# A change to a kernel

A Trainium2 kernel in raw Bass. Each change is traced through the code before it is run; then its result is given, and at the end why.

## The inputs

From the reference program:

~~~python
kernel_name = 'mk_gnn_ffn_d1_gnn_r8_20da40'
~~~

The reference program's inputs, by name, type and shape:

~~~text
x: float32 [1250, 512]
src: int32 [20000]
dst: int32 [20000]
edge_weight1: float32 [20000, 1]
L0_gnn_eps: float32 [4]
L0_gnn_We: float32 [4, 1, 512]
L0_gnn_be: float32 [4, 512]
L0_gnn_W1: float32 [4, 512, 512]
L0_gnn_b1: float32 [4, 512]
L0_gnn_gamma: float32 [4, 512]
L0_gnn_beta: float32 [4, 512]
L0_gnn_W2: float32 [4, 512, 512]
L0_gnn_b2: float32 [4, 512]
L0_ffn_gate_w: float32 [64, 512]
L0_ffn_w1: float32 [64, 512, 256]
L0_ffn_w3: float32 [64, 512, 256]
L0_ffn_w2: float32 [64, 256, 512]
L0_ffn_sw1: float32 [512, 512]
L0_ffn_sw3: float32 [512, 512]
L0_ffn_sw2: float32 [512, 512]
~~~

## The kernel

This version passes the check below. Parts that the changes do not touch are left out, as marked.

~~~python
import concourse.bass as bass
from concourse import mybir
from contextlib import ExitStack
F32, BF16 = mybir.dt.float32, mybir.dt.bfloat16
I32, U32 = mybir.dt.int32, mybir.dt.uint32
ALU = mybir.AluOpType
ACT = mybir.ActivationFunctionType
AX = mybir.AxisListType
P = 128
N, D, E, L = 1250, 512, 20000, 4
NT = -(-N // P)
NP = NT * P
LAST = N - (NT - 1) * P
KC = D // P
EP = 125
EC = E // EP
BN_EPS = LN_EPS = 1e-5
HB = NT // 2
HALF_MAX = (E - 1) // P + 1 + HB - 1
MAIN = [-(-E * HB * P // N // P) + HB // 2 + 1 + 3, -(-E * (N - HB * P) // N // P) + HB // 2 + 3]
MT = sum(MAIN)
RING = 8
assert MT % RING == 0
PARTS = [0, P, 3 * P, 6 * P, NP]
PRE = 2 * RING
BODY = 2 * KC * RING
assert PRE + BODY <= MAIN[1]
OVER = [HALF_MAX - m for m in MAIN]
OV0 = [MT + RING, MT + RING + OVER[0]]
COLS = MT + RING + sum(OVER)
B_AT = 1024
FULL = -(-E // P)
RROWS = FULL + 1
PADP = 32
PADS = RROWS * P - E
assert PADS % PADP == 0
NX, KX, HX = 64, 2, 256
CAP = 1024
SCALE = 2.5
XOVER = (N * KX - 1) // P
XT = NX + XOVER
XC = HX // P
WR = 4
EARLY = 4
REC = 4
class Chain:
    def __init__(self, engine, sem):
        self.engine, self.sem, self.base, self.n = engine, sem, 0, 0
    def __call__(self, instruction):
        self.mark(instruction)
        self.wait()
    def mark(self, instruction):
        instruction.then_inc(self.sem, 1)
        self.n += 1
    def count(self):
        return self.base + self.n
    def wait(self):
        self.engine.wait_ge(self.sem, self.count())
    def enter(self, i, per):
        self.before, self.per = self.base + self.n, per
        self.base, self.n = self.before + i * per, 0
    def leave(self, rounds):
        assert self.n == self.per, (self.n, self.per)
        self.base, self.n = self.before + rounds * self.per, 0
def at_least(engine, sem, value):
    if not isinstance(value, int) or value > 0:
        engine.wait_ge(sem, value)
def build(nc, x, src, dst, ew, eps, We, be, W1, b1, gamma, beta, W2, b2,
          gate_w, xw1, xw3, xw2, sw1, sw3, sw2, out, scratch):
    xb_dram, rec_dram, xn_dram, tok_dram, y_dram = scratch
    with ExitStack() as ctx:
        def sb(name, shape, dt=F32):
            return ctx.enter_context(nc.sbuf_tensor(name, shape, dt))
        def sem(name):
            return ctx.enter_context(nc.semaphore(name))
# ... lines 76 to 103 left out
        srcE, ewE, slotF, slotT, slotI, recE, memb, cumu = inside(
            turned, [(EP, (EC,), t) for t in (I32, F32, F32, F32, U32)]
            + [(EP, (EC, REC), F32), (EP, (NT + 1, EC), F32), (EP, (NT, EC), F32)])
        vrow, brow, tmpc, padrec = inside(
            hidden_, [(P, (COLS,), F32)] * 3 + [(PADP, (PADS // PADP, REC), F32)])
        dstE, buckI, buckE = inside(rows, [(EP, (EC + 1,), t) for t in (I32, I32, F32)])
# ... lines 110 to 123 left out
        prior = sb("prior", [EP, NT])
# ... lines 125 to 131 left out
        TS = sb("TS", [P, NT])
        Dd = sb("Dd", [P, NT + 1])
        DD = sb("DD", [P, NT])
        bankI = sb("bankI", [P, COLS], I32)
        NCH = -(-COLS // P)
        rowsel = sb("rowsel", [P, NCH], U32)
# ... lines 138 to 169 left out
        flagI = sb("flagI", [1, 2], I32)
        gw = sb("gw", [NX, D])
        gT = sb("gT", [P, KC, NX])
        valid = sb("valid", [P, 1])
        m8 = sb("m8", [P, NT, 8])
        i8 = sb("i8", [P, NT, 8], U32)
        i8f = sb("i8f", [P, NT, 8])
        cntx = sb("cntx", [P, NX])
        ovn = sb("ovn", [P, NX])
        ovnI = sb("ovnI", [P, NX], I32)
        ovs = sb("ovs", [P, NX])
        b128 = sb("b128", [P, NX])
        bdif = sb("bdif", [P, NX])
        sel = sb("sel", [P, KX, NT])
        selp = sb("selp", [P, KX, NT])
        selI = sb("selI", [P, KX, NT], I32)
        hiI = sb("hiI", [P, KX, NT], I32)
        slotx = sb("slotx", [P, KX, NT], U32)
        tabx = sb("tabx", [P, KX, NT], U32)
        tokid = sb("tokid", [P, NT], I32)
        tokT = sb("tokT", [P, XT], I32)
        ztab = sb("ztab", [P, XT], I32)
        sgm = sb("sgm", [P, NT, KX])
        gden = sb("gden", [P, NT])
        gate = sb("gate", [P, KX, NT])
        eovF = sb("eovF", [P, XOVER])
        eovI = sb("eovI", [P, XOVER], I32)
        nov = sb("nov", [P, 1], I32)
        shsig = sb("shsig", [P, 2, 320])
        w13 = sb("w13", [P, WR, KC, 2, HX])
        w2e = sb("w2e", [P, WR, XC, D])
        icur = sb("icur", [P, WR], I32)
        xe = ring[:, 0:WR, :]
        ps = ctx.enter_context(nc.psum_tensor("ps", [P, 8, D], F32))
        s_idle = sem("idle")
        s_const = sem("constants")
        s_colid = sem("column_numbers")
        s_zro = sem("zero_bf16")
        s_ldx = sem("x_loaded")
        s_ldd = sem("destinations_loaded")
        s_lde = sem("edges_loaded")
        s_padm = sem("pad_records_made")
        s_rec = sem("records_made")
        s_recw = sem("records_stored")
        s_slot = sem("slots_known")
        s_rot = sem("row_totals_known")
        s_cntp = sem("counts_summed")
        s_uns = sem("order_known")
        s_rsel = sem("row_numbers_ready")
        s_pc = sem("pool_constants")
        s_c4 = sem("pool_copies")
        s_gen = sem("dve_slots_chain")
        s_scat = sem("records_scattered")
        s_rowg = sem("record_rows_gathered")
        s_plane = sem("record_planes_turned")
        s_idx = sem("sources_ready")
        s_brow = sem("buckets_and_banks")
        s_tab = sem("tile_tables_ready")
        s_dve = sem("dve_chain")
        s_act = sem("act_chain")
        s_res = sem("residual_added")
        s_ln = sem("layernorm_sums")
        s_lnq = sem("layernorm_roots")
        s_lwe = sem("We_loaded")
        s_lw1 = sem("W1_loaded")
        s_lw2 = sem("W2_b2_loaded")
        s_lbe = sem("be_loaded")
        s_ldv = sem("vectors_loaded")
        s_vt = sem("vectors_turned")
        s_vec = sem("layer_vectors_ready")
        s_sg = sem("staged")
        s_st = sem("x_be_stored")
        s_first = sem("first_indices")
        s_g = [sem(f"gathered{k}") for k in range(RING)]
        s_y = sem("messages_summed")
        s_m = sem("messages_ready")
        s_free = sem("ring_slots_free")
        s_zero = sem("acc_zeroed")
        s_hin = sem("aggregate_read")
        s_tr = sem("bank_filled")
        s_ra = sem("bank_read_by_act")
        s_rd = sem("bank_read_by_dve")
        s_var = sem("bn_variance")
        s_root = sem("bn_root")
        s_bn = sem("bn_ready")
        s_gt = sem("hidden_ready")
        s_xs = sem("x_relu")
        s_og = [sem(f"over_gathered{h}") for h in range(2)]
        s_oi = [sem(f"over_index{h}") for h in range(2)]
        s_oy = [sem(f"over_summed{h}") for h in range(2)]
        s_om = [sem(f"over_message{h}") for h in range(2)]
        s_ou = [sem(f"over_used{h}") for h in range(2)]
        s_gw = sem("gate_loaded")
        s_gt4 = sem("gate_turned")
        s_gT = sem("gate_ready")
        s_ztab = sem("token_table_zero")
        s_ztw = sem("token_table_cleared")
        s_swl = sem("shared_weights_loaded")
        s_xn0 = sem("x_normed")
        s_xn = sem("tokens_normed")
        s_xnw = sem("tokens_stored")
        s_tr2 = sem("tokens_turned")
        s_ra2 = sem("turned_tokens_read")
        s_lg = sem("logits")
        s_gat = sem("top_scores")
        s_sgm = sem("top_sigmoids")
        s_run = sem("expert_members")
        s_pos = sem("expert_ranks")
        s_tabx = sem("token_slots")
        s_scx = sem("tokens_scattered")
        s_tok = sem("token_table_loaded")
        s_xrt = sem("expert_tables_ready")
        s_sp = sem("shared_products")
# ... lines 283 to 313 left out
        def hold(engine, s, value):
            engine.wait_ge(s, value)
            engine.sem_inc(s_idle, 1)
        def halves(l):
            return [(h, sum(MAIN[:h]), MAIN[h] // RING, MAIN[h] % RING) for h in range(2)]
        block = ctx.enter_context(nc.Block())
        @block.sync
        def _(sp):
            xr = x[0:(NT - 1) * P, :].rearrange("(t p) d -> p t d", p=P)
            sp.dma_start(dstE[:, 0:EC], dst.rearrange("(p c) -> p c", p=EP)).then_inc(s_ldd, 16)
            sp.wait_ge(s_const, 1)
            sp.dma_start(dstE[0:EP - 1, EC:EC + 1], dst.rearrange("(p c) -> p c", p=EP)[1:EP, 0:1],
                         allow_slow_non_contiguous=True).then_inc(s_ldd, 16)
            sp.dma_start(srcE[:, :], src.rearrange("(p c) -> p c", p=EP)).then_inc(s_lde, 16)
            sp.dma_start(ewE[:, :], ew.rearrange("(p c) o -> p (c o)", p=EP)).then_inc(s_lde, 16)
            sp.wait_ge(s_const, 2)
            sp.dma_start(hin[:, 0:NT - 1, :], xr).then_inc(s_ldx, 16)
            sp.dma_start(hin[0:LAST, NT - 1, :], x[(NT - 1) * P:N, :]).then_inc(s_ldx, 16)
# ... lines 332 to 345 left out
            def load_expert(e, k, done):
                sp.dma_start(w13[:, k, :, 0, :], xw1[bass.ds(e, 1), :, :].rearrange("o (p k) n -> (o p) k n", k=KC)).then_inc(done, 16)
                sp.dma_start(w13[:, k, :, 1, :], xw3[bass.ds(e, 1), :, :].rearrange("o (p k) n -> (o p) k n", k=KC)).then_inc(done, 16)
                sp.dma_start(w2e[:, k, :, :], xw2[bass.ds(e, 1), :, :].rearrange("o (p k) n -> (o p) k n", k=XC)).then_inc(done, 16)
# ... lines 350 to 381 left out
            def store_y(j, k):
                at_least(sp, s_yc, j + 1)
                sp.dma_start(y_dram[bass.ds(j * P, P), :], ysb[:, k, :]).then_inc(s_ys[k], 16)
            def expert_traffic(j, k):
                sp.wait_ge(s_g2, j - WR + 1)
                load_expert(j, k, s_w[k])
                if not isinstance(j, int) or j > WR:
                    store_y(j - WR - 1, (k - 1) % WR)
# ... lines 390 to 400 left out
                def traffic(o):
                    at_least(sp, s_va, o * 3)
                    e = sp.value_load(eovI[0:1, bass.ds(o, 1)], min_val=0, max_val=NX - 1)
                    load_expert(e, 0, s_vw)
                    sp.wait_ge(s_va, o * 3 + 3)
                    sp.dma_start(y_dram[bass.ds((o + NX) * P, P), :], ysb[:, 0, :]).then_inc(s_vs, 16)
                traffic(0)
                with sp.Fori(1, XOVER) as o:
                    traffic(o)
            for t in range(NT):
                sp.wait_ge(s_fa, t + 1)
                n = min(P, N - t * P)
                sp.dma_start(out[t * P:t * P + n, :], xs[0:n, t, :]).then_inc(s_out, 16)
            sp.wait_ge(s_out, 16 * NT)
        @block.gpsimd
        def _(pool):
            nc.gpsimd.memset(dstE[:, EC:EC + 1], 1 << 20).then_inc(s_const, 1)
            nc.gpsimd.memset(hin[:, NT - 1, :], 0.0).then_inc(s_const, 1)
            nc.gpsimd.memset(padrec[:, :, :], 0.0).then_inc(s_pc, 1)
            nc.gpsimd.memset(recE[:, :, 3], 0.0).then_inc(s_rec, 1)
            nc.gpsimd.memset(ones[:, :], 1.0).then_inc(s_pc, 1)
            nc.gpsimd.memset(ident[:, :], 0.0).then_inc(s_pc, 1)
            pool.wait_ge(s_pc, 3)
            nc.gpsimd.memset(padrec[:, :, 1], 65536.0).then_inc(s_padm, 1)
            nc.gpsimd.iota(colid[:, :], [[P, NCH]], base=0, channel_multiplier=1,
                           allow_small_or_imprecise_dtypes=True).then_inc(s_colid, 1)
            nc.gpsimd.affine_select(out=below[:, :], in_=ones[:, :], compare_op=ALU.is_gt, fill=0.0, base=0,
                                    pattern=[[1, P]], channel_multiplier=-1).then_inc(s_const, 1)
            nc.gpsimd.affine_select(out=ident[:, :], in_=ident[:, :], compare_op=ALU.not_equal, fill=1.0, base=0,
                                    pattern=[[-1, P]], channel_multiplier=1).then_inc(s_const, 1)
            nc.gpsimd.iota(lane[:, :], [[1, P]], base=0, channel_multiplier=0,
                           allow_small_or_imprecise_dtypes=True).then_inc(s_const, 1)
            for a, n, v in ((0, MAIN[0], 0), (MAIN[0], MAIN[1], B_AT), (MT, RING, 0),
                            (OV0[0], OVER[0], MAIN[0]), (OV0[1], OVER[1], B_AT + MAIN[1])):
                nc.gpsimd.iota(vrow[:, a:a + n], [[1, n]], base=v, channel_multiplier=0,
                               allow_small_or_imprecise_dtypes=True).then_inc(s_const, 1)
            nc.gpsimd.affine_select(out=valid[:, :], in_=ones[:, 0:1], compare_op=ALU.is_gt, fill=0.0, base=LAST,
                                    pattern=[[0, 1]], channel_multiplier=-1).then_inc(s_const, 1)
            nc.gpsimd.iota(tokid[:, :], [[P, NT]], base=0, channel_multiplier=1).then_inc(s_const, 1)
            pool.wait_ge(s_uns, 1)
            pool.wait_ge(s_recw, 32)
            recs = rec_dram.rearrange("r (e c) -> (r e) c", c=REC)
            unsorted = pool.value_load(unsI[0:1, 0:1], min_val=0, max_val=E)
            def scatter(i):
                nc.gpsimd.tensor_copy(rec4[:, :, :], recE[:, bass.ds(i * 4, 4), :]).then_inc(s_c4, 1)
                nc.gpsimd.tensor_copy(idx4[:, :], slotI[:, bass.ds(i * 4, 4)]).then_inc(s_c4, 1)
                hold(pool, s_c4, i * 2 + 2)
                for k in range(4):
                    pool.indirect_dma_start(recs, bass.IndirectOffsetOnAxis(ap=idx4[:, k:k + 1], axis=0),
                                            rec4[:, k, :], None).then_inc(s_scat, 16)
            with pool.If(unsorted > 0):
                pool.wait_ge(s_slot, 1)
                scatter(0)
                with pool.Fori(1, EC // 4) as i:
                    hold(pool, s_scat, 64 * i)
                    scatter(i)
                pool.wait_ge(s_scat, 64 * (EC // 4))
            pool.wait_ge(s_rsel, 1)
            pool.wait_ge(s_const, 12)
            for c in range(NCH):
                n = min(P, COLS - c * P)
                pool.indirect_dma_start(ring[0:n, c, :], None, rec_dram,
                                        bass.IndirectOffsetOnAxis(ap=rowsel[0:n, c:c + 1], axis=0)).then_inc(s_rowg, 16)
            nc.gpsimd.tensor_scalar(brow[:, :], vrow[:, :], 0.0, -1.0, ALU.mult, ALU.add).then_inc(s_brow, 1)
            for b in range(NT):
                pool.wait_ge(s_brow, b * 2 + 1)
                nc.gpsimd.tensor_scalar(tmpc[:, :], vrow[:, :], TS[:, b:b + 1], None, ALU.is_ge).then_inc(s_brow, 1)
                pool.wait_ge(s_brow, b * 2 + 2)
                nc.gpsimd.tensor_tensor(brow[:, :], brow[:, :], tmpc[:, :], ALU.add).then_inc(s_brow, 1)
            pool.wait_ge(s_brow, NT * 2 + 1)
            nc.gpsimd.tensor_scalar(tmpc[:, :], vrow[:, :], float(B_AT), float(-HB), ALU.is_ge, ALU.mult).then_inc(s_brow, 1)
            pool.wait_ge(s_brow, NT * 2 + 2)
            nc.gpsimd.tensor_tensor(tmpc[:, :], tmpc[:, :], brow[:, :], ALU.add).then_inc(s_brow, 1)
            pool.wait_ge(s_brow, NT * 2 + 3)
            nc.gpsimd.tensor_copy(bankI[:, :], tmpc[:, :]).then_inc(s_brow, 1)
            needed = [pool.value_load(flagI[0:1, h:h + 1], min_val=0, max_val=HALF_MAX) for h in range(2)]
            with pool.Fori(0, L) as l:
                hold(pool, s_st, (l + 1) * NT * 16)
                def gather(t, k):
                    hold(pool, s_free, l * MT + t + 1)
                    pool.indirect_dma_start(ring[:, k, :], None, xb_dram,
                                            bass.IndirectOffsetOnAxis(ap=cur[:, k:k + 1], axis=0)).then_inc(s_g[k], 16)
                for h, first, groups, rest in halves(l):
                    with pool.Fori(0, groups) as g:
                        for k in range(RING):
                            gather(first + g * RING + k, (first + k) % RING)
                    for k in range(rest):
                        gather(first + groups * RING + k, (first + k) % RING)
                    with pool.If(needed[h] > MAIN[h]):
                        with pool.Fori(0, OVER[h]) as o:
                            hold(pool, s_ou[h], l * OVER[h] + o + 1)
                            nc.gpsimd.tensor_copy(ovi[:, :], idxT[:, bass.ds(o + OV0[h], 1)]).then_inc(s_oi[h], 1)
                            hold(pool, s_oi[h], l * OVER[h] + o + 1)
                            pool.indirect_dma_start(ovx[:, :], None, xb_dram,
                                                    bass.IndirectOffsetOnAxis(ap=ovi[:, :], axis=0)).then_inc(s_og[h], 16)
            pool.wait_ge(s_const, 12)
            pool.wait_ge(s_ztw, 16)
            pool.wait_ge(s_tabx, 1)
            for k in range(KX):
                for t in range(NT):
                    n = min(P, N - t * P)
                    pool.indirect_dma_start(tok_dram, bass.IndirectOffsetOnAxis(ap=tabx[0:n, k, t:t + 1], axis=0),
                                            tokid[0:n, t:t + 1], None).then_inc(s_scx, 16)
            pool.wait_ge(s_tok, 16)
            pool.wait_ge(s_xnw, 16 * NT)
            def tokens(g, k):
                if not isinstance(g, int):
                    hold(pool, s_tx, (g - 1) * WR + k + 1)
                nc.gpsimd.tensor_copy(icur[:, k:k + 1], tokT[:, bass.ds(g * WR + k, 1)]).then_inc(s_ic, 1)
                hold(pool, s_ic, g * WR + k + 1)
                pool.indirect_dma_start(xe[:, k, :], None, xn_dram,
                                        bass.IndirectOffsetOnAxis(ap=icur[:, k:k + 1], axis=0)).then_inc(s_xg[k], 16)
            for k in range(WR):
                tokens(0, k)
            with pool.Fori(1, NX // WR) as g:
                for k in range(WR):
                    tokens(g, k)
            pool.wait_ge(s_xrt, 1)
            over = pool.value_load(nov[0:1, 0:1], min_val=0, max_val=XOVER)
            with pool.If(over > 0):
                pool.wait_ge(s_tx, NX)
                def over_tokens(o):
                    if not isinstance(o, int):
                        hold(pool, s_vp, o * 4)
                    nc.gpsimd.tensor_copy(icur[:, 0:1], tokT[:, bass.ds(o + NX, 1)]).then_inc(s_vi, 1)
                    hold(pool, s_vi, o + 1)
                    pool.indirect_dma_start(xe[:, 0, :], None, xn_dram,
                                            bass.IndirectOffsetOnAxis(ap=icur[:, 0:1], axis=0)).then_inc(s_vg, 16)
                over_tokens(0)
                with pool.Fori(1, XOVER) as o:
                    over_tokens(o)
# ... lines 532 to 542 left out
        def _(act):
# ... lines 544 to 561 left out
            with act.Fori(0, L) as l:
                def message(t, k):
                    act.wait_ge(s_y, (l * MT + t + 1) * 2)
                    nc.scalar.activation(ring[:, k, :], ring[:, k, :], ACT.Relu).then_inc(s_m, 1)
                    nc.scalar.copy(cur[:, k:k + 1], idxT[:, bass.ds(t + RING, 1)]).then_inc(s_m, 1)
                def turned_in(t, bank):
                    act.wait_ge(s_tr, l * 36 + (t if t < HB else t - HB + 13) + 1)
                    nc.scalar.copy(hinT[:, :, t * P:(t + 1) * P],
                                   ps[:, bank, :].rearrange("p (k n) -> p k n", k=KC)).then_inc(s_ra, 1)
                def product(h, q, c, bank):
                    act.wait_ge(s_tr, l * 36 + h * 13 + HB + q * KC + c + 1)
                    nc.scalar.activation(h1T[:, c, bass.ds(q * 320 + h * HB * P, 320)], ps[:, bank, 0:320], ACT.Identity,
                                         bias=vec[:, 0, c:c + 1]).then_inc(s_ra, 1)
                with act.Fori(0, MAIN[0] // RING) as g:
# ... lines 576 to 579 left out
                def overflow(h):
                    with act.If(needed[h] > MAIN[h]):
                        with act.Fori(0, OVER[h]) as o:
                            act.wait_ge(s_oy[h], (l * OVER[h] + o + 1) * 2)
                            nc.scalar.activation(ovx[:, :], ovx[:, :], ACT.Relu).then_inc(s_om[h], 1)
                overflow(0)
                hold(act, s_vec, l + 1)
                for t in range(PRE):
                    message(MAIN[0] + t, (MAIN[0] + t) % RING)
                    if t % RING == RING - 1:
                        for b in range(3) if t < RING else range(3, HB):
                            turned_in(b, 5 + b % 3)
                with act.Fori(0, 2) as q:
# ... lines 593 to 598 left out
                overflow(1)
                for b in range(HB):
                    turned_in(HB + b, 5 + (13 + b) % 3)
                for q in range(2):
                    for c in range(KC):
                        product(1, q, c, 5 + (13 + HB + q * KC + c) % 3)
                act.wait_ge(s_var, 1 + l + 1)
                nc.scalar.activation(bsq[:, :], bve[:, :], ACT.Sqrt).then_inc(s_root, 1)
# ... lines 607 to 628 left out
            def turned(j, k):
                act.wait_ge(s_tx, j + 1)
                at_least(act, s_g1, j - 1)
                nc.scalar.copy(xeT[:, k % 2, :, :].rearrange("p k n -> p (k n)"), ps[:, k % 2, :]).then_inc(s_xt, 1)
            def sigmoid(j, k):
                act.wait_ge(s_g1, j + 1)
                at_least(act, s_hh, j - 1)
                nc.scalar.activation(sg[:, k % 2, :], ps[:, 2 + k % 2, 0:HX], ACT.Sigmoid).then_inc(s_sig, 1)
            def result(j, k, turn):
                act.wait_ge(s_g2, j + 1)
                at_least(act, s_ys[k], turn * 16)
                nc.scalar.copy(ysb[:, k, :], ps[:, 6 + k % 2, :]).then_inc(s_yc, 1)
            def step(g, k):
                j = g * WR + k
                static = isinstance(j, int)
                if not static or j < NX:
                    sigmoid(j, k)
                if not static or j + 1 < NX:
                    turned(j + 1, (k + 1) % WR)
                if not static or j >= 1:
                    result(j - 1, (k - 1) % WR, g + (k - 1) // WR)
# ... lines 650 to 661 left out
                def over_act(o):
                    act.wait_ge(s_vp, o * 4 + 1)
                    nc.scalar.copy(xeT[:, 0, :, :].rearrange("p k n -> p (k n)"), ps[:, 0, :]).then_inc(s_va, 1)
                    act.wait_ge(s_vp, o * 4 + 2)
                    nc.scalar.activation(sg[:, 0, :], ps[:, 2, 0:HX], ACT.Sigmoid).then_inc(s_va, 1)
                    act.wait_ge(s_vp, o * 4 + 4)
                    at_least(act, s_vs, o * 16)
                    nc.scalar.copy(ysb[:, 0, :], ps[:, 6, :]).then_inc(s_va, 1)
# ... lines 670 to 673 left out
        def _(dve):
            chain = Chain(dve, s_dve)
            V = nc.vector
            def rsqrt_step():
                chain(V.reciprocal(t1[:, :], t1[:, :]))
                chain(V.tensor_tensor(t2[:, :], t1[:, :], t1[:, :], ALU.mult))
                chain(V.tensor_tensor(t2[:, :], t2[:, :], t0[:, :], ALU.mult))
                chain(V.tensor_scalar(t2[:, :], t2[:, :], -0.5, 1.5, ALU.mult, ALU.add))
                chain(V.tensor_tensor(t1[:, :], t1[:, :], t2[:, :], ALU.mult))
# ... lines 683 to 689 left out
            shift = 0
            for a, v in ((MAIN[0], B_AT), (MT, 0), (OV0[0], MAIN[0]), (OV0[1], B_AT + MAIN[1])):
                chain(V.tensor_scalar(tcol[:, :], colid[:, :], float(a), float(v - a - shift), ALU.is_ge, ALU.mult))
                chain(V.tensor_tensor(vcol[:, :], vcol[:, :], tcol[:, :], ALU.add))
                shift = v - a
# ... lines 695 to 697 left out
            for b in range(NT):
                chain.mark(V.tensor_scalar(memb[:, b, :], buckE[:, 0:EC], float(b), None, ALU.is_equal))
            chain(V.tensor_tensor(memb[:, NT, :], buckE[:, 0:EC], buckE[:, 1:EC + 1], ALU.is_gt))
            V.tensor_reduce(rowtot[:, :], memb[:, :, :], AX.X, ALU.add).then_inc(s_rot, 1)
            dve.wait_ge(s_cntp, 2)
            chain(V.tensor_copy(cnt[:, :], ps[:, 1, 0:NT + 1]))
            V.tensor_copy(unsI[:, :], cnt[0:1, NT:NT + 1]).then_inc(s_uns, 1)
            chain(V.tensor_tensor_scan(upto[:, :], cnt[:, 0:NT], zrow[:, 0:NT], 0.0, ALU.add, ALU.add))
            chain(V.tensor_tensor(start[:, :], upto[:, :], cnt[:, 0:NT], ALU.subtract))
            chain.mark(V.tensor_copy(rowI[:, 0, :], start[:, :]))
            chain(V.tensor_scalar(rowI[:, 1, :], upto[:, :], -1.0, None, ALU.add))
            chain(V.tensor_scalar(rowI[:, :, :], rowI[:, :, :], 7, None, ALU.arith_shift_right))
            chain(V.tensor_copy(row01[:, :, :], rowI[:, :, :]))
            chain(V.scalar_tensor_tensor(tiles[:, :], row01[:, 1, :], 1.0, row01[:, 0, :], ALU.add, ALU.subtract))
            for h in range(2):
                s = slice(h * HB, (h + 1) * HB)
                chain(V.tensor_tensor_scan(TS[:, s], tiles[:, s], zrow[:, 0:HB], float(h * B_AT), ALU.add, ALU.add))
            chain.mark(V.tensor_scalar(flagI[0:1, 0:1], TS[0:1, HB - 1:HB], 0.0, None, ALU.add))
            chain(V.tensor_scalar(flagI[0:1, 1:2], TS[0:1, NT - 1:NT], float(-B_AT), None, ALU.add))
            chain.mark(V.memset(Dd[:, 0:1], 0.0))
            chain(V.tensor_tensor(TS[:, :], TS[:, :], tiles[:, :], ALU.subtract))
            chain(V.tensor_tensor(Dd[:, 1:NT + 1], row01[:, 0, :], TS[:, :], ALU.subtract))
            chain(V.tensor_tensor(DD[:, :], Dd[:, 1:NT + 1], Dd[:, 0:NT], ALU.subtract))
            cols = [P, NCH, NT]
            chain(V.tensor_tensor(ccol[:, :, :], vcol[:, :].unsqueeze(2).broadcast_to(cols),
                                  TS[:, :].unsqueeze(1).broadcast_to(cols), ALU.is_ge))
            chain(V.tensor_tensor(ccol[:, :, :], ccol[:, :, :], DD[:, :].unsqueeze(1).broadcast_to(cols), ALU.mult))
            chain(V.tensor_reduce(tcol[:, :], ccol[:, :, :], AX.X, ALU.add))
            chain(V.tensor_tensor(tcol[:, :], tcol[:, :], vcol[:, :], ALU.add))
            V.tensor_scalar(rowsel[:, :], tcol[:, :], float(FULL), None, ALU.min).then_inc(s_rsel, 1)
            unsorted = dve.value_load(unsI[0:1, 0:1], min_val=0, max_val=E)
            with dve.If(unsorted > 0):
                slots = Chain(dve, s_gen)
                slots(V.tensor_tensor(prior[:, :], ps[0:EP, 0, 0:NT], start[0:EP, :], ALU.add))
                for b in range(NT):
                    slots(V.tensor_tensor_scan(cumu[:, b, :], memb[:, b, :], zrow[0:EP, :], 0.0, ALU.add, ALU.add))
                    slots(V.tensor_scalar(slotT[:, :], cumu[:, b, :], prior[:, b:b + 1], -1.0, ALU.add, ALU.add))
                    slots(V.tensor_tensor(slotT[:, :], slotT[:, :], memb[:, b, :], ALU.mult))
                    if b == 0:
                        slots(V.tensor_copy(slotF[:, :], slotT[:, :]))
                    else:
                        slots(V.tensor_tensor(slotF[:, :], slotF[:, :], slotT[:, :], ALU.add))
                V.tensor_copy(slotI[:, :], slotF[:, :]).then_inc(s_slot, 1)
            dve.wait_ge(s_ldx, 48)
            for t in range(NT):
                chain.mark(V.bn_stats(st[:, t, :], hin[:, t, :]))
            chain.wait()
            for t in range(NT):
                chain.mark(V.bn_aggr(mv[:, t, :], st[:, t, :]))
            chain.wait()
            V.tensor_scalar(t0[:, :], mv[:, :, 1], LN_EPS, None, ALU.add).then_inc(s_ln, 1)
            dve.wait_ge(s_lnq, 1)
            rsqrt_step()
            V.scalar_tensor_tensor(t2[:, :], mv[:, :, 0], -1.0, t1[:, :], ALU.mult, ALU.mult).then_inc(s_ln, 1)
            dve.wait_ge(s_lbe, 16)
            for t in range(NT):
                dve.wait_ge(s_xn0, t + 1)
                V.tensor_tensor(hin[:, t, :], xs[:, t, :], beb[:, :], ALU.add).then_inc(s_sg, 1)
            dve.wait_ge(s_plane, 1)
            V.tensor_copy(idxT[:, :], ps[:, 0, 0:COLS]).then_inc(s_idx, 1)
            chain(V.tensor_copy(wT[:, :], ps[:, 2, 0:COLS]))
            chain(V.tensor_scalar(epsb[:, :], epsb[:, :], 1.0, None, ALU.add))
            dve.wait_ge(s_brow, NT * 2 + 4)
            V.scalar_tensor_tensor(dloc[:, :], brow[:, :], float(-P), ps[:, 1, 0:COLS], ALU.mult, ALU.add).then_inc(s_tab, 1)
            dve.wait_ge(s_tab, 1)
            dve.wait_ge(s_vt, 1)
            chain(V.tensor_copy(vecs[:, :, :, :].rearrange("p v l c -> p (v l c)"), ps[:, 7, 0:3 * L * KC]))
            dve.wait_ge(s_gt4, 1)
            chain(V.tensor_copy(gT[:, :, :].rearrange("p k e -> p (k e)"), ps[:, 6, 0:KC * NX]))
            dve.sem_inc(s_rd, 10)
            needed = [dve.value_load(flagI[0:1, h:h + 1], min_val=0, max_val=HALF_MAX) for h in range(2)]
            with dve.Fori(0, L) as l:
                chain.enter(l, CH_LAYER)
                V.tensor_copy(vec[:, :, :], vecs[:, :, bass.ds(l, 1), :].rearrange("p v o c -> p v (o c)")).then_inc(s_vec, 1)
                hold(dve, s_lwe, (l + 1) * 16)
                def edges(t, k, turn):
                    dve.wait_ge(s_g[k], (l * (MT // RING) + turn + 1) * 16)
                    V.tensor_scalar(oneh[:, k, :], lane[:, :], dloc[:, bass.ds(t, 1)], None, ALU.is_equal).then_inc(s_y, 1)
                    V.scalar_tensor_tensor(ring[:, k, :], web[:, :], wT[:, bass.ds(t, 1)], ring[:, k, :],
                                           ALU.mult, ALU.add).then_inc(s_y, 1)
                for h, first, groups, rest in halves(l):
                    with dve.Fori(0, groups) as g:
                        for k in range(RING):
                            edges(first + g * RING + k, (first + k) % RING, g + (first + k) // RING)
                    for k in range(rest):
                        edges(first + groups * RING + k, (first + k) % RING, groups + (first + k) // RING)
                    with dve.If(needed[h] > MAIN[h]):
                        with dve.Fori(0, OVER[h]) as o:
                            dve.wait_ge(s_og[h], (l * OVER[h] + o + 1) * 16)
                            V.tensor_scalar(ovh[:, :], lane[:, :], dloc[:, bass.ds(o + OV0[h], 1)], None,
                                            ALU.is_equal).then_inc(s_oy[h], 1)
                            V.scalar_tensor_tensor(ovx[:, :], web[:, :], wT[:, bass.ds(o + OV0[h], 1)], ovx[:, :],
                                                   ALU.mult, ALU.add).then_inc(s_oy[h], 1)
                        hold(dve, s_ou[h], (l + 1) * OVER[h] + 1)
                    dve.wait_ge(s_free, RING + l * MT + first + MAIN[h])
                    for b in range(HB):
                        t = h * HB + b
                        if h == 0:
                            dve.wait_ge(s_xs, l * NT + NT)
                        V.scalar_tensor_tensor(hin[:, t, :], xs[:, t, :], epsb[:, bass.ds(l, 1)], ps[:, b, :],
                                               ALU.mult, ALU.add).then_inc(s_hin, 1)
                for h in range(2):
                    for q in range(2):
                        for c in range(KC):
                            a = h * HB * P + q * 320
                            n = min(320, N - a)
                            dve.wait_ge(s_ra, l * 26 + h * 13 + HB + q * KC + c + 1)
                            chain.mark(V.bn_stats(bst[:, c, h * 2 + q, :], h1T[:, c, a:a + n]))
                hold(dve, s_dve, chain.count())
                for c in range(KC):
                    chain.mark(V.bn_aggr(bmv[:, c, :], bst[:, c, :, :].rearrange("p a b -> p (a b)")))
                chain.wait()
                V.tensor_scalar(bve[:, :], bmv[:, :, 1], BN_EPS, None, ALU.add).then_inc(s_var, 1)
                dve.wait_ge(s_root, l + 1)
                chain(V.reciprocal(brs[:, :], bsq[:, :]))
                chain(V.tensor_tensor(bt[:, :], brs[:, :], bve[:, :], ALU.mult))
                chain(V.scalar_tensor_tensor(bt[:, :], bt[:, :], -0.5, brs[:, :], ALU.mult, ALU.mult))
                chain(V.scalar_tensor_tensor(brs[:, :], bt[:, :], 1.5, brs[:, :], ALU.add, ALU.mult))
                dve.wait_ge(s_vec, l + 1)
                chain(V.tensor_tensor(bscale[:, :], brs[:, :], vec[:, 1, :], ALU.mult))
                chain(V.tensor_tensor(bt[:, :], bmv[:, :, 0], bscale[:, :], ALU.mult))
                V.tensor_tensor(bshift[:, :], vec[:, 2, :], bt[:, :], ALU.subtract).then_inc(s_bn, 1)
                hold(dve, s_lw2, (l + 1) * 32)
                def second(t):
                    dve.wait_ge(s_tr, l * 36 + 26 + t + 1)
                    return V.tensor_tensor(xs[:, t, :], ps[:, 5 + (26 + t) % 3, :], b2b[:, :], ALU.add).then_inc(s_rd, 1)
# ... lines 824 to 865 left out
            for t in range(NT):
                chain(V.tensor_tensor(run[:, t + 1, :], run[:, t, :], both[:, t, :], ALU.add))
            V.tensor_scalar(b128[:, :], lane[:, 0:NX], float(P), None, ALU.mult).then_inc(s_run, 1)
            def shared(u):
                q, c = divmod(u, KC)
                v = h1T[:, c, q * 320:(q + 1) * 320]
                dve.wait_ge(s_ssg, u + 1)
                chain(V.tensor_tensor(v, shsig[:, u % 2, :], ps[:, 4 + u % 2 * 2, 0:320], ALU.mult))
                V.tensor_tensor(v, v, ps[:, 5 + u % 2 * 2, 0:320], ALU.mult).then_inc(s_shh, 1)
# ... lines 875 to 880 left out
            chain(V.tensor_copy(cntx[:, :], ps[:, 3, 256:256 + NX]))
            chain(V.tensor_scalar(ovn[:, :], cntx[:, :], float(P - 1), None, ALU.add))
            chain(V.tensor_copy(ovnI[:, :], ovn[:, :]))
            chain(V.tensor_scalar(ovnI[:, :], ovnI[:, :], 7, None, ALU.arith_shift_right))
# ... lines 885 to 888 left out
            chain(V.tensor_tensor(bdif[:, :], ovs[:, :], ovn[:, :], ALU.subtract))
            chain(V.tensor_scalar(bdif[:, :], bdif[:, :], float(NX - 1), float(P), ALU.add, ALU.mult))
            chain(V.tensor_tensor(bdif[:, :], bdif[:, :], b128[:, :], ALU.subtract))
            shared(2)
            chain(V.tensor_scalar(slotm[:, :, :], pos[:, :, :], float(P), None, ALU.is_ge))
            chain(V.tensor_tensor(slotm[:, :, :], slotm[:, :, :], bdif[:, :].unsqueeze(1).broadcast_to(every), ALU.mult))
            chain(V.tensor_tensor(slotm[:, :, :], slotm[:, :, :], b128[:, :].unsqueeze(1).broadcast_to(every), ALU.add))
# ... lines 896 to 905 left out
            chain(V.tensor_scalar(selI[:, :, :], selI[:, :, :], P - 1, None, ALU.bitwise_and))
            V.scalar_tensor_tensor(tabx[:, :, :], selI[:, :, :], float(XT), hiI[:, :, :], ALU.mult, ALU.add).then_inc(s_tabx, 1)
            dve.wait_ge(s_sgm, 1)
            chain(V.tensor_tensor(gden[:, :], sgm[:, :, 0], sgm[:, :, 1], ALU.add))
            chain(V.tensor_scalar(gden[:, :], gden[:, :], 1e-20, None, ALU.add))
            chain(V.reciprocal(gden[:, :], gden[:, :]))
            chain(V.tensor_scalar(selp[:, :, :], selp[:, :, :], float(CAP), SCALE, ALU.is_lt, ALU.mult))
            for k in range(KX):
                chain(V.tensor_tensor(gate[:, k, :], sgm[:, :, k], gden[:, :], ALU.mult))
# ... lines 915 to 917 left out
            chain(V.tensor_tensor(cmpx[:, :, :], lane[:, 0:XOVER].unsqueeze(2).broadcast_to(ovall),
                                  ovs[:, :].unsqueeze(1).broadcast_to(ovall), ALU.is_ge))
            chain(V.tensor_reduce(eovF[:, :], cmpx[:, :, :], AX.X, ALU.add))
            chain(V.tensor_scalar(eovF[:, :], eovF[:, :], float(NX - 1), None, ALU.min))
            V.tensor_copy(eovI[:, :], eovF[:, :]).then_inc(s_xrt, 1)
            for u in range(4 + KX, 16):
                shared(u)
            def shared_sum(t):
                dve.wait_ge(s_so, t + 1)
                V.tensor_tensor(xs[:, t, :], xs[:, t, :], ps[:, t % 2, :], ALU.add).then_inc(s_sod, 1)
            for t in range(EARLY):
                shared_sum(t)
            def hidden(j, k):
                dve.wait_ge(s_sig, j + 1)
                at_least(dve, s_th, j - 1)
                V.tensor_tensor(hh[:, k % 2, :], sg[:, k % 2, :], ps[:, 2 + k % 2, 0:HX], ALU.mult).then_inc(s_hm, 1)
                dve.wait_ge(s_hm, j + 1)
                V.tensor_tensor(hh[:, k % 2, :], hh[:, k % 2, :], ps[:, 2 + k % 2, HX:2 * HX], ALU.mult).then_inc(s_hh, 1)
            def hidden_turned(j, k):
                dve.wait_ge(s_th, j + 1)
                at_least(dve, s_g2, j - 1)
                hold(dve, s_th, j + 1)
                V.tensor_copy(hT[:, k % 2, :, :].rearrange("p k n -> p (k n)"), ps[:, 4 + k % 2, 0:XC * P]).then_inc(s_ht, 1)
            def step(g, k):
                j = g * WR + k
                static = isinstance(j, int)
                if not static or j < NX:
                    hidden(j, k)
                    hidden_turned(j, k)
            for k in range(WR):
                step(0, k)
            with dve.Fori(1, NX // WR) as g:
                for k in range(WR):
                    step(g, k)
            over = dve.value_load(nov[0:1, 0:1], min_val=0, max_val=XOVER)
            with dve.If(over > 0):
                with dve.Fori(0, XOVER) as o:
                    dve.wait_ge(s_va, o * 3 + 2)
                    V.tensor_tensor(hh[:, 0, :], sg[:, 0, :], ps[:, 2, 0:HX], ALU.mult).then_inc(s_vd, 1)
                    dve.wait_ge(s_vd, o * 3 + 1)
                    V.tensor_tensor(hh[:, 0, :], hh[:, 0, :], ps[:, 2, HX:2 * HX], ALU.mult).then_inc(s_vd, 1)
                    hold(dve, s_vp, o * 4 + 3)
                    V.tensor_copy(hT[:, 0, :, :].rearrange("p k n -> p (k n)"), ps[:, 4, 0:XC * P]).then_inc(s_vd, 1)
            for u in range(KX * NT):
                t, k = u // KX, u % KX
                n = min(P, N - t * P)
                if k == 0:
                    if t + EARLY < NT:
                        shared_sum(t + EARLY)
                    dve.wait_ge(s_sod, t + 1)
                dve.wait_ge(s_yg[u % RING], 16 * (u // RING + 1))
                if k:
                    dve.wait_ge(s_fa2, u)
                last = V.scalar_tensor_tensor(xs[0:n, t, :], ring[0:n, u % RING, :], gate[0:n, k, t:t + 1], xs[0:n, t, :],
                                              ALU.mult, ALU.add)
                last.then_inc(s_fa2, 1)
                if k:
                    dve.wait_ge(s_fa2, u + 1)
                    dve.sem_inc(s_fa, 1)
        @block.tensor
        def _(pe):
            T = nc.tensor
            pe.wait_ge(s_rot, 1)
            pe.wait_ge(s_const, 5)
            T.matmul(ps[0:EP, 0, 0:NT], below[0:EP, 0:EP], rowtot[:, 0:NT], start=True, stop=True).then_inc(s_cntp, 1)
            T.matmul(ps[:, 1, 0:NT + 1], ones[0:EP, :], rowtot[:, :], start=True, stop=True).then_inc(s_cntp, 1)
            pe.wait_ge(s_rowg, 16 * NCH)
            for f in range(3):
                for c in range(NCH):
                    n = min(P, COLS - c * P)
                    last = T.transpose(ps[:, f, c * P:c * P + n], ring[0:n, c, :].rearrange("p (e f) -> p f e", f=REC)[:, f, :],
                                       ident[0:n, 0:n])
            last.then_inc(s_plane, 1)
            pe.wait_ge(s_ldv, 48)
            T.transpose(ps[:, 7, 0:3 * L * KC], vrows[:, :], ident[0:3 * L * KC, 0:3 * L * KC]).then_inc(s_vt, 1)
            pe.wait_ge(s_gw, 16)
            for k in range(KC):
                last = T.transpose(ps[:, 6, k * NX:(k + 1) * NX], gw[:, :].rearrange("e (p k) -> e k p", k=KC)[:, k, :], ident[0:NX, 0:NX])
            last.then_inc(s_gt4, 1)
            pe.wait_ge(s_tab, 1)
            pe.wait_ge(s_zro, 1)
            pe.sem_inc(s_ou[0], 1)
            pe.sem_inc(s_ou[1], 1)
            needed = [pe.value_load(flagI[0:1, h:h + 1], min_val=0, max_val=HALF_MAX) for h in range(2)]
            with pe.Fori(0, L) as l:
                def clear(h):
                    for b in range(HB):
                        if h == 1:
                            pe.wait_ge(s_hin, 1 + l * NT + b + 1)
                        T.matmul(ps[:, b, :], zeros_h[:, 0:P], zeros_h[:, :], start=True, stop=False, skip_group_check=True)
                def add(t, k):
                    bank = pe.value_load(bankI[0:1, bass.ds(t, 1)], min_val=0, max_val=HB - 1)
                    pe.wait_ge(s_m, (l * MT + t + 1) * 2)
                    T.matmul(ps[:, bass.ds(bank, 1), :], oneh[:, k, :], ring[:, k, :], start=False, stop=False,
                             skip_group_check=True).then_inc(s_free, 1)
                def freed(u):
                    if u < 3:
                        pe.wait_ge(s_rd, 10 + (l * NT) + (u - 3 + 1 + 0) + 0)
                    elif u - 3 < 26:
                        pe.wait_ge(s_ra, l * 26 + u - 3 + 1)
                    else:
                        pe.wait_ge(s_rd, 10 + l * NT + u - 3 - 26 + 1)
                def overflow(h):
                    with pe.If(needed[h] > MAIN[h]):
                        with pe.Fori(0, OVER[h]) as o:
                            bank = pe.value_load(bankI[0:1, bass.ds(o + OV0[h], 1)], min_val=0, max_val=HB - 1)
                            pe.wait_ge(s_om[h], l * OVER[h] + o + 1)
                            T.matmul(ps[:, bass.ds(bank, 1), :], ovh[:, :], ovx[:, :], start=False, stop=False,
                                     skip_group_check=True).then_inc(s_ou[h], 1)
                def turn_in(t, use):
                    pe.wait_ge(s_hin, 1 + l * NT + t + 1)
                    freed(use)
                    for k in range(KC):
                        last = T.transpose(ps[:, 5 + use % 3, k * P:(k + 1) * P],
                                           hin[:, t, :].rearrange("p (d k) -> p k d", k=KC)[:, k, :], ident[:, :])
                    last.then_inc(s_tr, 1)
                def product(h, q, c, bank):
                    for k in range(KC):
                        last = T.matmul(ps[:, bank, 0:320], w1s[:, k, c * P:(c + 1) * P],
                                        hinT[:, k, bass.ds(q * 320 + h * HB * P, 320)], start=k == 0, stop=k == KC - 1)
                    last.then_inc(s_tr, 1)
                clear(0)
                with pe.Fori(0, MAIN[0] // RING) as g:
                    for k in range(RING):
                        add(g * RING + k, k)
                for t in range(MAIN[0] // RING * RING, MAIN[0]):
                    add(t, t % RING)
                overflow(0)
                clear(1)
                for t in range(PRE):
                    add(MAIN[0] + t, (MAIN[0] + t) % RING)
                    if t == RING // 2 - 1:
                        for b in range(3):
                            turn_in(b, b)
                    if t == RING // 2 + RING - 1:
                        for b in range(3, HB):
                            turn_in(b, b)
                hold(pe, s_lw1, (l + 1) * 16)
                with pe.Fori(0, 2) as q:
                    for c in range(KC):
                        for k in range(RING):
                            add(MAIN[0] + PRE + (q * KC + c) * RING + k, (MAIN[0] + k) % RING)
                            if k == RING // 2 - 1:
                                pe.wait_ge(s_ra, l * 26 + q * KC + c + HB + (0 if c < 1 else -1))
                                product(0, q, c, 6 + c % 2)
                for t in range(MAIN[0] + PRE + BODY, MT):
                    add(t, t % RING)
                overflow(1)
                pe.wait_ge(s_ra, l * 26 + 13)
                for b in range(HB):
                    turn_in(HB + b, 13 + b)
                pe.wait_ge(s_ra, l * 26 + 13 + HB)
                for q in range(2):
                    for c in range(KC):
                        use = 13 + HB + q * KC + c
                        freed(use)
                        product(1, q, c, 5 + use % 3)
# ... lines 1075 to 1099 left out
            def shared_up(u):
                q, c = divmod(u, KC)
                at_least(pe, s_shh, u - 1)
                for v, w in ((4, w1s), (5, w3s)):
                    for k in range(KC):
                        last = T.matmul(ps[:, v + u % 2 * 2, 0:320], w[:, k, c * P:(c + 1) * P], hinT[:, k, q * 320:(q + 1) * 320],
                                        start=k == 0, stop=k == KC - 1)
                last.then_inc(s_sp, 1)
# ... lines 1108 to 1117 left out
            def shared_down(t):
                pe.wait_ge(s_shh, KC * (((t + 1) * P - 1) // 320 + 1))
                at_least(pe, s_sod, t - 1)
                for k in range(KC):
                    last = T.matmul(ps[:, t % 2, :], h1T[:, k, t * P:(t + 1) * P], w2s[:, k, :], start=k == 0, stop=k == KC - 1)
                last.then_inc(s_so, 1)
# ... lines 1124 to 1126 left out
            def turn_x(k):
                for c in range(KC):
                    last = T.transpose(ps[:, k % 2, c * P:(c + 1) * P],
                                       xe[:, k, :].rearrange("p (d k) -> p k d", k=KC)[:, c, :], ident[:, :])
                return last
            def up(k):
                for c in range(KC):
                    last = T.matmul(ps[:, 2 + k % 2, :], xeT[:, k % 2, c, :], w13[:, k, c, :, :].rearrange("p a n -> p (a n)"),
                                    start=c == 0, stop=c == KC - 1)
                return last
            def turn_h(k):
                for c in range(XC):
                    last = T.transpose(ps[:, 4 + k % 2, c * P:(c + 1) * P],
                                       hh[:, k % 2, :].rearrange("p (d k) -> p k d", k=XC)[:, c, :], ident[:, :])
                return last
            def down(k):
                for c in range(XC):
                    last = T.matmul(ps[:, 6 + k % 2, :], hT[:, k % 2, c, :], w2e[:, k, c, :], start=c == 0, stop=c == XC - 1)
                return last
            def turned(j, k, turn):
                pe.wait_ge(s_xg[k], (turn + 1) * 16)
                at_least(pe, s_xt, j - 1)
                turn_x(k).then_inc(s_tx, 1)
# ... lines 1150 to 1193 left out
CH_LAYER = 16 + 4 + 6
_INS = ["x", "src", "dst", "edge_weight1", "L0_gnn_eps", "L0_gnn_We", "L0_gnn_be", "L0_gnn_W1", "L0_gnn_b1",
        "L0_gnn_gamma", "L0_gnn_beta", "L0_gnn_W2", "L0_gnn_b2", "L0_ffn_gate_w", "L0_ffn_w1", "L0_ffn_w3",
        "L0_ffn_w2", "L0_ffn_sw1", "L0_ffn_sw3", "L0_ffn_sw2"]
def kernel(**inputs):
# ... lines 1199 to 1203 left out
    for name in _INS:
        a = np.ascontiguousarray(inputs[name])
        arrays[f"in_{name}"] = a
        args.append(nc.dram_tensor(f"in_{name}", a.shape, mybir.dt.from_np(a.dtype), kind="ExternalInput").ap())
    out = nc.dram_tensor("out", (N, D), F32, kind="ExternalOutput").ap()
    scratch = [nc.dram_tensor("x_rows", (NP, D), F32).ap(), nc.dram_tensor("records", (RROWS, P * REC), F32).ap(),
               nc.dram_tensor("token_rows", (NP, D), F32).ap(), nc.dram_tensor("token_table", (P * XT, 1), I32).ap(),
               nc.dram_tensor("expert_rows", (XT * P, D), F32).ap()]
# ... lines 1212 to 1214 left out
~~~

## The check

Each version is built for the chip and then run in the instruction-level simulator with its race detector on. The run must end, and the outputs must be finite and agree with the reference within bounds. A version can fail by a data race, a semaphore race, a deadlock, NaN or inf, wrong values, a read of memory that it has not written, or a refusal by the build. The simulator fills memory that was never written with NaN and refuses most reads of bytes that still belong to an earlier tile.

## Change 1, to the kernel above

~~~diff
--- before.py
+++ after.py
@@ -223,7 +223,6 @@
         s_rowg = sem("record_rows_gathered")
         s_plane = sem("record_planes_turned")
         s_idx = sem("sources_ready")
-        s_brow = sem("buckets_and_banks")
         s_tab = sem("tile_tables_ready")
         s_dve = sem("dve_chain")
         s_act = sem("act_chain")
@@ -456,23 +455,10 @@
                     scatter(i)
                 pool.wait_ge(s_scat, 64 * (EC // 4))
             pool.wait_ge(s_rsel, 1)
-            pool.wait_ge(s_const, 12)
             for c in range(NCH):
                 n = min(P, COLS - c * P)
                 pool.indirect_dma_start(ring[0:n, c, :], None, rec_dram,
                                         bass.IndirectOffsetOnAxis(ap=rowsel[0:n, c:c + 1], axis=0)).then_inc(s_rowg, 16)
-            nc.gpsimd.tensor_scalar(brow[:, :], vrow[:, :], 0.0, -1.0, ALU.mult, ALU.add).then_inc(s_brow, 1)
-            for b in range(NT):
-                pool.wait_ge(s_brow, b * 2 + 1)
-                nc.gpsimd.tensor_scalar(tmpc[:, :], vrow[:, :], TS[:, b:b + 1], None, ALU.is_ge).then_inc(s_brow, 1)
-                pool.wait_ge(s_brow, b * 2 + 2)
-                nc.gpsimd.tensor_tensor(brow[:, :], brow[:, :], tmpc[:, :], ALU.add).then_inc(s_brow, 1)
-            pool.wait_ge(s_brow, NT * 2 + 1)
-            nc.gpsimd.tensor_scalar(tmpc[:, :], vrow[:, :], float(B_AT), float(-HB), ALU.is_ge, ALU.mult).then_inc(s_brow, 1)
-            pool.wait_ge(s_brow, NT * 2 + 2)
-            nc.gpsimd.tensor_tensor(tmpc[:, :], tmpc[:, :], brow[:, :], ALU.add).then_inc(s_brow, 1)
-            pool.wait_ge(s_brow, NT * 2 + 3)
-            nc.gpsimd.tensor_copy(bankI[:, :], tmpc[:, :]).then_inc(s_brow, 1)
             needed = [pool.value_load(flagI[0:1, h:h + 1], min_val=0, max_val=HALF_MAX) for h in range(2)]
             with pool.Fori(0, L) as l:
                 hold(pool, s_st, (l + 1) * NT * 16)
@@ -757,9 +743,14 @@
             V.tensor_copy(idxT[:, :], ps[:, 0, 0:COLS]).then_inc(s_idx, 1)
             chain(V.tensor_copy(wT[:, :], ps[:, 2, 0:COLS]))
             chain(V.tensor_scalar(epsb[:, :], epsb[:, :], 1.0, None, ALU.add))
-            dve.wait_ge(s_brow, NT * 2 + 4)
+            dve.wait_ge(s_const, 11)
+            chain(V.tensor_scalar(brow[:, :], vrow[:, :], 0.0, -1.0, ALU.mult, ALU.add))
+            for b in range(NT):
+                chain(V.scalar_tensor_tensor(brow[:, :], vrow[:, :], TS[:, b:b + 1], brow[:, :], ALU.is_ge, ALU.add))
             V.scalar_tensor_tensor(dloc[:, :], brow[:, :], float(-P), ps[:, 1, 0:COLS], ALU.mult, ALU.add).then_inc(s_tab, 1)
-            dve.wait_ge(s_tab, 1)
+            chain(V.tensor_scalar(tmpc[:, :], vrow[:, :], float(B_AT), float(-HB), ALU.is_ge, ALU.mult))
+            V.tensor_tensor(bankI[:, :], tmpc[:, :], brow[:, :], ALU.add).then_inc(s_tab, 1)
+            dve.wait_ge(s_tab, 2)
             dve.wait_ge(s_vt, 1)
             chain(V.tensor_copy(vecs[:, :, :, :].rearrange("p v l c -> p (v l c)"), ps[:, 7, 0:3 * L * KC]))
             dve.wait_ge(s_gt4, 1)
@@ -994,7 +985,7 @@
             for k in range(KC):
                 last = T.transpose(ps[:, 6, k * NX:(k + 1) * NX], gw[:, :].rearrange("e (p k) -> e k p", k=KC)[:, k, :], ident[0:NX, 0:NX])
             last.then_inc(s_gt4, 1)
-            pe.wait_ge(s_tab, 1)
+            pe.wait_ge(s_tab, 2)
             pe.wait_ge(s_zro, 1)
             pe.sem_inc(s_ou[0], 1)
             pe.sem_inc(s_ou[1], 1)
~~~

### Trace

1. The diff, hunk by hunk.
- Hunk 1 deletes semaphore `s_brow`.
- Hunk 2, Pool: drops `pool.wait_ge(s_const, 12)` ahead of the three record gathers into `ring`, and drops all work on `brow`, `tmpc` and `bankI`.
- Hunk 3, Vector: replaces the `s_brow` wait with `dve.wait_ge(s_const, 11)`. It adds one init of `brow`, NT fused compare-adds, `tmpc` and `bankI`. `s_tab` now gets two increments, and Vector waits for 2.
- Hunk 4, PE: `pe.wait_ge(s_tab, 1)` becomes 2.

2. Constants. NT = 10, HB = 5. MAIN[0] = 80+2+1+3 = 86, MAIN[1] = 77+2+3 = 82, MT = 168. HALF_MAX = 156+1+4 = 161, OVER = [75, 79], COLS = 168+8+154 = 330, NCH = 3. No allocation grows, and `vrow`, `brow` and `tmpc` keep their shapes.

3. Does 11 on `s_const` cover every writer of `vrow`? Increments on Pool in order: `dstE` memset 1, `hin` memset 2, `below` 3, `ident` 4, `lane` 5, the five `vrow` iotas 6 to 10, `valid` 11, `tokid` 12. The iotas cover [0,86), [86,168), [168,176), [176,251) and [251,330), hence all 330 columns. Reaching 11 needs the fifth iota complete provided increments come in order. The Trainium skill's GPSIMD page says an instruction completes when all eight cores are done, and each core takes its share of N+1 only after its share of N, so completions keep program order. The wait also covers `valid`; `tokid` is used only by Pool, which keeps its later `pool.wait_ge(s_const, 12)`.

4. Did the removed 12 protect the record gathers? They read `rowsel` and `rec_dram` and write `ring[0:n, c, :]`. `rowsel` is covered by `pool.wait_ge(s_rsel, 1)`; the records by `pool.wait_ge(s_recw, 32)` and, when unsorted, the `s_scat` wait. None of the constant tiles is an operand. No dependence is lost there.

5. Pool next loads `flagI`. Its two writers are `chain.mark(...)` followed by `chain(...)`, which waits for both, and `s_rsel` is raised later on Vector. The load stays ordered without any `s_brow` wait.

6. New Vector sequence. `chain(V.tensor_scalar(brow, vrow, 0.0, -1.0, mult, add))` gives -1 everywhere. Trip b = 0: `(vrow >= TS[:,0]) + brow`, then a chain wait. Trip b = 4 reads the sum written by b = 3, completed through the same wait. Trip b = 9 is followed by a wait before `dloc` reads `brow`. Operand order matches the engine's use elsewhere: `(in0 op0 scalar) op1 in1`, as in `dloc`. Output equal to in1 at the same addresses is an element-for-element update, and both start at partition 0, so the two-quadrant hazard does not arise.

7. Are the values equal to the old ones? Old: `tmpc = vrow >= TS`, `brow += tmpc`. New: the same sum, with small integers exact in fp32. For v = 0 in half 0, TS[0] = 0 gives at least one hit, while the second half's TS entries start at 1024 and give none. So 0 to 4 results there. For v = 1024 and up, all first-half entries hit, giving 5 to 9. `tmpc` is -5 there and 0 below, so `bankI` lies in 0 to 4. The min/max of `bank` in `add` is respected.

8. Is TS in its final form at this place? It was last written by `TS - tiles` under a chain wait, on this same engine, before `rowsel`. Nothing printed rewrites it afterward.

9. `bankI` is now written from two fp32 inputs with an I32 output. The sum is integral, so conversion has no rounding question. Similar arithmetic into integer outputs appears in `tabx` and `rowsel`, and both SBUF operands suit Vector. The low-precision concern touches no accumulation here.

10. Hazards between the unchained neighbours. `dloc` reads `brow` and PSUM bank 1; the next op writes `tmpc` from `vrow`; neither overlaps. `bankI` reads `tmpc` after its chain wait and `brow`, which nobody writes. `dloc` has just one PSUM input.

11. `s_tab` counts: `dloc` 1, `bankI` 2, both from Vector. Can 2 be met while `dloc` is open? No, both increments are required. PE then runs `clear(0)` on banks 0 to 4 and value-loads `bankI`. Bank 0 and 2 reads (`idxT`, `wT`) precede on Vector; `wT` has a chain wait and `idxT` is ahead of it in the FIFO. Bank 1 is read by `dloc`, counted in `s_tab`. PE work meanwhile touches banks 7 and 6 only, so no bank is shared.

12. Aliasing: `vrow`, `brow`, `tmpc` lie inside `hidden_`. The definition is left out. Moving the work later asks whether anything writes that storage between `s_rsel` and `s_tab`. In the passing version `dloc` itself read `brow` at this very spot, so `brow`'s lifetime already reached it; `vrow` and `tmpc` now reach it too. Printed writers of a candidate such as `h1T` begin with `product`, which waits on `s_tr`, raised by PE only after `s_tab` >= 2. That orders them after the `tmpc` and `vrow` reads. The printed lines give no writer in between.

13. First layer's ring traffic: gathers wait on `s_free` whose initial increments are left out. The record planes are turned by PE before `s_plane`, and this path never depended on `s_brow`.

14. Deadlock? Vector waits for `s_const` 11, raised by Pool behind only `s_pc` 3. Pool's gathers need `s_rsel`, which Vector raised earlier; PE's planes need `s_rowg`. No cycle: PE's wait for `s_tab` 2 comes after `s_plane`, `s_vt` and `s_gt4`, and Vector needs only `s_plane` before it. 

15. Chain counts: twelve more increments of `s_dve` before the layer loop. `chain.enter` takes `before` from the running count and `hold(dve, s_dve, chain.count())` follows it; no chained op was added inside a layer, so CH_LAYER = 26 stands. Every printed use of `s_brow` is removed; an unseen waiter cannot be judged.

16. Weighing: no fault follows from the printed lines. The riskiest new access is PE's load of `bankI`, written last by Vector, closed by `pe.wait_ge(s_tab, 2)`; next is Vector's `vrow` read, closed by `dve.wait_ge(s_const, 11)`. The remaining doubt is the left-out aliasing. The forecast is a pass.

Verdict before the run: it passes the check (chance of passing: 91 in 100).

### Result

The version passed the check.

## Why change 1 passed

A near version failed with a data race:

~~~text
RaceCondition: Single-core race (core 0)
READ(valid) without proper synchronization with prior op WRITE(valid) which is Pool instruction #22, but this READ is only synchronized with Pool instructions through #21.
Prior Instruction I-442 :  PL TensorScalarAffineSelect out=[dt.float32@valid_set:[[1, 128], [1, 1]]] in=[R[Pool_zero], dt.float32@ones_set:[[128, 128], [1, 1]]] base=98 pattern=[[0, 1]] channel_multiplier=-1 compare_op=AluOpType.is_gt fill_value=nan  update:S[constants]++1
[cut]
~~~

From that version to this one:

~~~diff
--- before.py
+++ after.py
@@ -744,5 +744,5 @@
             chain(V.tensor_copy(wT[:, :], ps[:, 2, 0:COLS]))
             chain(V.tensor_scalar(epsb[:, :], epsb[:, :], 1.0, None, ALU.add))
-            dve.wait_ge(s_const, 10)
+            dve.wait_ge(s_const, 11)
             chain(V.tensor_scalar(brow[:, :], vrow[:, :], 0.0, -1.0, ALU.mult, ALU.add))
             for b in range(NT):
~~~

The easiest thing to break was a protection that went with the removed block. In the passing kernel Pool ran `pool.wait_ge(s_const, 12)` before its `brow` work, and Vector then ran `dve.wait_ge(s_brow, NT * 2 + 4)`. That wait carried order for every Pool constant, including `valid`, which the new arithmetic does not touch.

The five `vrow` iotas are `s_const` increments 6 to 10, so 10 would satisfy the moved arithmetic. The `affine_select` that writes `valid` is increment 11. The version keeps `dve.wait_ge(s_const, 11)`, which covers both.

The near version had 10 in that line and nothing else different. Its message reports a READ of `valid` synchronized only through Pool instruction #21, while the write (I-442) is #22. The message is cut before the reader, and no printed line reads `valid`. A later Vector instruction is likely.

The rule comes from the message: a read of what a compute instruction wrote must be synchronized with that instruction's engine through that instruction, here Pool instruction #22. The moved intermediate results are ordered by chain waits, and `dloc` and `bankI` by `dve.wait_ge(s_tab, 2)` on Vector and `pe.wait_ge(s_tab, 2)` on PE.

On a chip. No chip run of this version is shown, and a pass in the simulator leaves that open.

The trace in hindsight. The forecast was right. Step 3 decided it: it counted the increments and noted "The wait also covers `valid`". It did not see that `valid` alone needs the 11, and step 16 ties that line to `vrow`, for which 10 is enough.

Step 14 is false in "Vector needs only `s_plane` before it": Vector also waits for PE's `s_cntp` at 2, raised earlier, so there is still no cycle.

Step 12 rested on the left-out `inside` and on a guess that `h1T` shares `hidden_`. The pass settles, for the simulator, that no racing writer hits `vrow` or `tmpc`, and that no waiter on `s_brow` remained.

To carry over. When work moves between engines and a semaphore wait is removed with it, list every tile that wait ordered, including ones the moved code does not use, and check the replacement count against each writer's increment.
